# A change to a kernel

A Trainium2 kernel in raw Bass. Each change is traced through the code before it is run; then its result is given, and at the end why.

## The inputs

From the reference program:

~~~python
kernel_name = 'mk_seq_postln_d1_jaxref_r4_a4bc7a'
~~~

The reference program's inputs, by name, type and shape:

~~~text
L0_attn_x: float32 [8, 2048, 256]
L0_attn_W_in: float32 [256, 1024]
L0_attn_conv_w: float32 [512, 1, 4]
L0_attn_conv_b: float32 [512]
L0_attn_W_xproj: float32 [512, 33]
L0_attn_A_log: float32 [512, 16]
L0_attn_D: float32 [512]
L0_attn_W_out: float32 [512, 256]
L0_ffn_w_gate: float32 [704, 256]
L0_ffn_w_up: float32 [704, 256]
L0_ffn_w_down: float32 [256, 704]
~~~

## The kernel

This version passes the check below. Parts that the changes do not touch are left out, as marked.

~~~python
from contextlib import ExitStack
import concourse.bass as bass
from concourse import mybir
ALU = mybir.AluOpType
ACT = mybir.ActivationFunctionType
AX_X = mybir.AxisListType.X
F32 = mybir.dt.float32
F32R = mybir.dt.float32r
BF16 = mybir.dt.bfloat16
P = 128
TPS = 4
ST = TPS * P
EPS = 1e-5
QB = 16
TWO22 = 4194304.0
TIE = 1.0 - 2.0 ** -24
HALF_STEP = 1.5 * TWO22
def at_least(eng, sem, value):
    if isinstance(value, int) and value <= 0:
        return
    eng.wait_ge(sem, value)
def capped(value, top):
    return min(value, top) if isinstance(value, int) else value
def block_kernel(nc, x, x_t, W_in, conv_w, conv_b, W_xproj, D_skip, W_out, w_gate, w_up, w_down, out):
    B, L, DM = x.shape
    DI = W_in.shape[1] // 2
    NS = (W_xproj.shape[1] - 1) // 2
    NX = W_xproj.shape[1]
    KC = conv_w.shape[2]
    FF = w_gate.shape[0]
    KM = DM // P
    NB = DI // P
    SPS = L // ST
    NSUP = B * SPS
    NT = NSUP * TPS
    FC = FF // P
    FR = FF - FC * P
    H3 = 3 * NS
    QX = DM // QB
    QH = FF // QB
# ... lines 41 to 44 left out
    with ExitStack() as ctx:
        def sb(name, shape, dt=F32):
            return ctx.enter_context(nc.sbuf_tensor(name, shape, dt))
        def sem(name):
            return ctx.enter_context(nc.semaphore(name))
# ... lines 50 to 59 left out
        dsk = sb("dsk", [P, NB])
# ... lines 61 to 63 left out
        szr = sb("szr", [P, NB, SPS, ST])
        xcr = sb("xcr", [P, NB, SPS, ST])
        ctr = sb("ctr", [H3, SPS, ST], F32R)
        r1 = sb("r1", [P, TPS, DM])
        xin = sb("xin", [P, KM, ST])
        xt_hi = sb("xt_hi", [P, KM, ST], F32R)
        xt_lo = sb("xt_lo", [P, KM, ST], F32R)
# ... lines 71 to 82 left out
        hcat = sb("hcat", [H3, DI], F32R)
# ... lines 84 to 104 left out
        pgu = ctx.enter_context(nc.psum_tensor("pgu", [P, 3 * 512], F32))
        pa = ctx.enter_context(nc.psum_tensor("pa", [P, 512], F32))
        pb = ctx.enter_context(nc.psum_tensor("pb", [P, 512], F32))
        pc = ctx.enter_context(nc.psum_tensor("pc", [P, 512], F32))
        pd = ctx.enter_context(nc.psum_tensor("pd", [P, 512], F32))
        pe_ = ctx.enter_context(nc.psum_tensor("pe_", [P, 512], F32))
# ... lines 111 to 123 left out
        xin_landed = sem("xin_landed")
        xt_h = sem("xt_h")
        xt_l = sem("xt_l")
# ... lines 127 to 133 left out
        xc_saved = [sem("xc_saved0"), sem("xc_saved1")]
# ... lines 135 to 137 left out
        ssm_added = sem("ssm_added")
        z_pe = sem("z_pe")
        z_ready = sem("z_ready")
# ... lines 141 to 148 left out
        h_ready = sem("h_ready")
        ct_pe = sem("ct_pe")
        ct_ready = sem("ct_ready")
        y_pe = sem("y_pe")
        yd_done = sem("yd_done")
        g_ready = sem("g_ready")
        xres_landed = [sem("xres_landed0"), sem("xres_landed1")]
        o_pe = sem("o_pe")
# ... lines 157 to 187 left out
        NWEIGHTS = 7
        flat_sz = szr[:, :, :, :].rearrange("p a b c -> p (a b c)")
        flat_xc = xcr[:, :, :, :].rearrange("p a b c -> p (a b c)")
        GW = (FC + 1) * DM
# ... lines 192 to 198 left out
        GQ = GW // QB
# ... lines 200 to 206 left out
        W_DONE = {(half, n): count for half, n, count in W_STEPS}
        def blocks(ap):
            return ap.rearrange("p (n k) -> p n k", k=QB)
        def spread(ap):
            return ap.unsqueeze(2).broadcast_to([P, ap.shape[1], QB])
        def walk(body, fori, last=1):
            for s in range(2):
                body(-SPS, s, -1, s)
            with fori(2, SPS) as s:
                body(-SPS, s, -1, s)
            for s in range(SPS):
                body(s, s + SPS, 0, s)
            with fori(1, B - last) as b:
                for s in range(SPS):
                    body(b * SPS + s, b * SPS + s + SPS, b, s)
            for b in range(B - last, B):
                for s in range(SPS):
                    body(b * SPS + s, b * SPS + s + SPS, b, s)
            for s in range(2):
                body(NSUP + s, NSUP + SPS + s, B, s)
        def wait_apart(eng, *waits):
            waits = [(sm, v if isinstance(v, int) else eng.to_reg(v)) for sm, v in waits
                     if not (isinstance(v, int) and v <= 0)]
            eng.wait_ge(id_ready, 2)
            for sm, v in waits:
                eng.wait_ge(sm, v)
        def exists(number, top=NT):
            return not isinstance(number, int) or 0 <= number < top
        def ring_place(s, j):
            if j > 0:
                return j - 1, s
            return NB - 1, ((s + SPS - 1) % SPS if isinstance(s, int) else s - 1)
        def late_y(j, s):
            return j == 0 and isinstance(s, int) and s == 0
        def tail_here(j, s, sg):
            return exists(sg - 1, NSUP) and j == (0 if late_y(0, s) else 1)
        block = ctx.enter_context(nc.Block())
        @block.sync
        def _(q):
            for raw, w in ((raw_g, w_gate), (raw_u, w_up)):
                v = raw.rearrange("p (c k) -> p c k", c=FC + 1)
                q.dma_start(v[:, 0:FC, :], w[0:FC * P, :].rearrange("(c p) k -> p c k", p=P))\
                    .then_inc(gu_landed, 16)
                q.dma_start(v[0:FR, FC, :], w[FC * P:FF, :]).then_inc(gu_landed, 16)
            q.dma_start(raw_in.rearrange("p (k n) -> p k n", k=KM),
                        W_in.rearrange("(k p) n -> p k n", p=P)).then_inc(w_landed, 16)
            q.dma_start(raw_d.rearrange("p (m k) -> p m k", m=KM),
                        w_down.rearrange("(m p) k -> p m k", p=P)).then_inc(w_landed, 16)
            q.dma_start(wout[:, :, :], W_out.rearrange("(c p) n -> p c n", p=P)).then_inc(w_landed, 16)
            q.dma_start(wxp[:, :, :], W_xproj.rearrange("(c p) n -> p c n", p=P)).then_inc(w_landed, 16)
            q.dma_start(cw[:, :, :], conv_w.rearrange("(c p) a k -> p c (a k)", p=P)).then_inc(w_landed, 16)
            with nc.allow_non_contiguous_dma(reason="512 values, once"):
                q.dma_start(cb[:, :], conv_b.rearrange("(c p) -> p c", p=P)).then_inc(w_landed, 16)
                q.dma_start(dsk[:, :], D_skip.rearrange("(c p) -> p c", p=P)).then_inc(w_landed, 16)
            q.dma_start(xin[:, :, :], xcols[0]).then_inc(xin_landed, 16)
            def body(i, sg, b, s):
                for j in range(TPS):
                    u, w = 4 * sg + j, 4 * i + j
                    v, to, tz = u - 1, w - 4, w - 8
                    if exists(to + 1):
                        at_least(q, r_done, to)
                        q.dma_start(xres[:, (j + 1) % 2, :], xtile[to + 1])\
                            .then_inc(xres_landed[(j + 1) % 2], 16)
                    if j == 1 and exists(sg, NSUP) and not (isinstance(sg, int) and sg == NSUP - 1):
                        q.wait_ge(xt_h, 2 * sg + 2)
                        q.wait_ge(xt_l, 2 * sg + 2)
                        q.dma_start(xin[:, :, :], xcols[sg + 1]).then_inc(xin_landed, 16)
                    if exists(v):
                        jb, sb_ = ring_place(s, j)
                        wait_apart(q, (xc_ready, v + 1), (yd_done, w))
                        q.dma_start(xcr[:, jb, sb_, :], xcs[:, jb % 2, :]).then_inc(xc_saved[jb % 2], 16)
                    if exists(tz):
                        q.wait_ge(out_ready, tz + 1)
                        q.dma_start(of[tz], outb[:, j % 2, :]).then_inc(out_saved[j % 2], 16)
            walk(body, q.Fori, last=2)
            for k in range(2):
                q.wait_ge(out_saved[k], 16 * (NT // 2))
        @block.gpsimd
        def _(pool):
# ... lines 286 to 294 left out
            for n, width in enumerate(W_WIDTH):
                pool.wait_ge(wq_link, W_DONE[2, n])
                pool.tensor_tensor(blocks(quant_w[n][:, 0:width]), blocks(w_big[n][:, 0:width]),
                                   spread(w_small[n][1][:, 0:width // QB]), ALU.mult).then_inc(wq_ready, 1)
            def gate(i, j, s, w):
                pool.wait_ge(yd_done, w + 1)
                pool.wait_ge(z_ready, w + 1)
                pool.tensor_tensor(g[:, s % 2, j, :], g[:, s % 2, j, :], szr[:, j, s, :], ALU.mult)\
                    .then_inc(g_ready, 1)
            def body(i, sg, b, s):
                for j in range(TPS):
                    u, w = 4 * sg + j, 4 * i + j
                    v, to, tx, tg, td, tz = u - 1, w - 4, w - 5, w - 6, w - 7, w - 8
                    p1, p2 = exists(sg, NSUP), exists(i, NSUP)
                    if p2 and not late_y(j, s):
                        gate(i, j, s, w)
                    if p1:
                        wait_apart(pool, (conv, 2 * u))
                        if isinstance(s, int) and s == 0:
                            pool.memset(xps[:, 0:KC - 1], 0.0).then_inc(hist_set, 1)
                        else:
                            pool.tensor_copy(xps[:, 0:KC - 1], hist[:, j, :]).then_inc(hist_set, 1)
                    if exists(tx):
                        pool.wait_ge(xq_link, 6 * tx + 6)
                        at_least(pool, xq_pe, tx)
                        pool.tensor_tensor(blocks(xv[:, :]), blocks(xnq[:, :]), spread(qsx[:, 1, :]),
                                           ALU.mult).then_inc(xprod_done, 1)
                    if j == 0 and exists(v):
                        st = sg - 1
                        wait_apart(pool, (ssm_added, 4 * st + 4), (ct_pe, st))
                        c_in = ssm[:, :, 1 + NS:NX]
                        c2 = ccat[:, :, :].rearrange("p t (a n) -> p t a n", a=3)
                        pool.tensor_copy(c2[:, :, 0, :].bitcast(F32R), c_in)
                        pool.tensor_copy(c2[:, :, 2, :].bitcast(F32R), c_in).then_inc(cc_hi, 1)
                        pool.wait_ge(cc_hi, st + 1)
                        pool.tensor_tensor(c2[:, :, 1, :].bitcast(F32R), c_in, c2[:, :, 0, :], ALU.subtract)\
                            .then_inc(cc_ready, 1)
                    if exists(to):
                        wait_apart(pool, (mv1_done, to + 1), (r1_ready, to))
                        pool.tensor_scalar(rs1[:, :], mv1[:, 1:2], EPS, None, ALU.add).then_inc(rs1_eps, 1)
                        pool.wait_ge(rs1_eps, to + 1)
                        pool.tensor_tensor(rs1[:, :], rs1[:, :], nhalf[:, :], ALU.pow).then_inc(rs1_done, 1)
                        wait_apart(pool, (rs1_done, to + 1))
                        pool.tensor_scalar(nm1[:, :], mv1[:, 0:1], rs1[:, :], -1.0, ALU.mult, ALU.mult)\
                            .then_inc(nm1_done, 1)
                    if p1:
                        wait_apart(pool, (hist_set, u + 1), (xp_copied, u + 1))
                        pool.tensor_copy(hist[:, j, :], xps[:, ST:ST + KC - 1])
                        wait_apart(pool, (first_tap, u + 1))
                        pool.tensor_tensor(acc[:, :], acc[:, :], tap0[:, :], ALU.add).then_inc(tap_done, 1)
                    if exists(tg):
                        pool.wait_ge(hq_link, 6 * tg + 6)
                        pool.tensor_tensor(blocks(hbuf[:, FF:2 * FF]), blocks(hnq[:, :]),
                                           spread(qsh[:, 1, :]), ALU.mult).then_inc(hprod_done, 1)
                    if exists(td):
                        wait_apart(pool, (mv2_done, td + 1), (out_ready, td))
                        pool.tensor_scalar(rs2[:, :], mv2[:, 1:2], EPS, None, ALU.add).then_inc(rs2_eps, 1)
                        pool.wait_ge(rs2_eps, td + 1)
                        pool.tensor_tensor(rs2[:, :], rs2[:, :], nhalf[:, :], ALU.pow).then_inc(rs2_done, 1)
                        wait_apart(pool, (rs2_done, td + 1))
                        pool.tensor_scalar(nm2[:, :], mv2[:, 0:1], rs2[:, :], -1.0, ALU.mult, ALU.mult)\
                            .then_inc(nm2_done, 1)
                    if p2 and late_y(j, s):
                        gate(i, j, s, w)
            walk(body, pool.Fori)
        def weight_groups():
            groups = []
            for n, base in ((0, 0), (1, FF)):
                for k in range(KM):
                    rows = [(c, P if c < FC else FR) for c in range(FC + 1)]
                    for part in (rows[0:4], rows[4:]):
                        pieces = [(quant_w[n][0:m, c * DM + k * P:c * DM + (k + 1) * P], m)
                                  for c, m in part]
                        width = sum(m for _, m in part)
                        lo = base + part[0][0] * P
                        groups.append((P, pieces, wgu_hi[:, k, lo:lo + width], wgu_lo[:, k, lo:lo + width]))
            for c in range(FC + 1):
                m = P if c < FC else FR
                pieces = [(quant_w[2][:, h * FF + c * P:h * FF + c * P + m], P) for h in range(KM)]
                groups.append((m, pieces, wd_hi[0:m, c, :], wd_lo[0:m, c, :]))
            return groups
        W_GROUPS = weight_groups()
        W_NEEDS = [1] * 4 + [2] * 4 + [3] * (FC + 1)
        @block.tensor
        def _(pe):
# ... lines 380 to 392 left out
            def split_product(bank, n, pairs):
                for m, (lhsT, rhs) in enumerate(pairs):
                    mm = pe.matmul(bank, lhsT, rhs, start=(m == 0), stop=(m == len(pairs) - 1))
                return mm
            def y_product(j, s, b, i, w, ssm_before):
                wait_apart(pe, (h_ready, b + 1), (ct_ready, i + 1), (yd_done, w), (ssm_added, ssm_before))
                pe.matmul(pc[:, :], hcat[:, j * P:(j + 1) * P], ctr[:, s, :], start=True, stop=True)\
                    .then_inc(y_pe, 1)
            def projection(bank, cols):
                return split_product(bank, ST, [(win_hi[:, k, cols], xt_hi[:, k, :]) for k in range(KM)]
                                     + [(win_hi[:, k, cols], xt_lo[:, k, :]) for k in range(KM)]
                                     + [(win_lo[:, k, cols], xt_hi[:, k, :]) for k in range(KM)])
            def z_product(j, s, u, sg):
                at_least(pe, z_ready, u)
                if j == 0:
                    pe.wait_ge(xt_l, 2 * sg + 2)
                projection(pb[:, :], slice(DI + j * P, DI + (j + 1) * P)).then_inc(z_pe, 1)
            def partial_state(sg, y_before):
                pe.wait_ge(dB_ready, sg)
                pe.wait_ge(xct_copied, 4 * sg)
                pe.wait_ge(ssm_added, 4 * sg)
                at_least(pe, yd_done, y_before)
                for t in range(TPS):
                    mm = pe.matmul(pc[0:H3, :], dB[:, t, :], xct[:, t, :],
                                   start=(t == 0), stop=(t == TPS - 1))
                mm.then_inc(h_pe, 1)
            def transposed_c(sg, xp_before, xct_before):
                wait_apart(pe, (cc_ready, sg), (xp_copied, xp_before), (xct_copied, xct_before))
                for t in range(TPS):
                    mm = pe.transpose(pa[0:H3, t * P:(t + 1) * P], ccat[:, t, :], ident[:, :])
                mm.then_inc(ct_pe, 1)
            def output_projection(i, j, s, to, td):
                pe.wait_ge(g_ready, 4 * i)
                at_least(pe, hqT_hi, 2 * td + 2)
                at_least(pe, hqT_lo, 2 * td + 2)
                at_least(pe, r_done, to)
                for c in range(NB):
                    mm = pe.matmul(pd[:, 0:DM], g[:, (s + 1) % 2, c, j * P:(j + 1) * P],
                                   wout[:, c, :], start=(c == 0), stop=(c == NB - 1))
                mm.then_inc(o_pe, 1)
            def transposed_x(td, tx):
                pe.wait_ge(xprod_done, tx + 1)
                at_least(pe, hqT_hi, 2 * td + 1)
                at_least(pe, hqT_lo, 2 * td + 1)
                at_least(pe, xqT_lo, tx)
                for c in range(KM):
                    mm = pe.transpose(pe_[:, c * P:(c + 1) * P], xv[:, c * P:(c + 1) * P], ident[:, :])
                mm.then_inc(xq_pe, 1)
            def transposed_conv(j, jb, sg, u, v, p1):
                pe.wait_ge(xc_ready, v + 1)
                if p1:
                    pe.wait_ge(xp_copied, u + 1)
                if j == 1:
                    at_least(pe, ct_ready, sg)
                for t in range(TPS):
                    mm = pe.transpose(pa[:, t * P:(t + 1) * P], xcs[:, jb % 2, t * P:(t + 1) * P],
                                      ident[:, :])
                mm.then_inc(xct_pe, 1)
            def state_projection(j, jb, s, sg, v, w):
                pe.wait_ge(xc_ready, v + 1)
                at_least(pe, yd_done, w if late_y(j, s) else w + 1)
                at_least(pe, ssm_added, v)
                if j == 1:
                    at_least(pe, h_added, sg)
                for t in range(TPS):
                    mm = pe.matmul(pc[:, t * NX:(t + 1) * NX], xcs[:, jb % 2, t * P:(t + 1) * P],
                                   wxp[:, jb, :], start=True, stop=True)
                mm.then_inc(ssm_pe, 1)
# ... lines 461 to 471 left out
            def gate_and_up(tg):
                pe.wait_ge(xqT_hi, tg + 1)
                pe.wait_ge(xqT_lo, tg + 1)
                at_least(pe, h_done, tg)
                for lo in range(0, 2 * FF, 512):
                    hi_ = min(lo + 512, 2 * FF)
                    pairs = [(xqT[:, k, :], wgu_hi[:, k, lo:hi_]) for k in range(KM)] \
                        + [(xqT[:, k, :], wgu_lo[:, k, lo:hi_]) for k in range(KM)] \
                        + [(xqT[:, KM + k, :], wgu_hi[:, k, lo:hi_]) for k in range(KM)]
                    mm = split_product(pgu[:, lo:hi_], hi_ - lo, pairs)
                mm.then_inc(gu_pe, 1)
            def body(i, sg, b, s):
                for j in range(TPS):
                    u, w = 4 * sg + j, 4 * i + j
                    v, to, tx, tg, td, tz = u - 1, w - 4, w - 5, w - 6, w - 7, w - 8
                    p1, p2 = exists(sg, NSUP), exists(i, NSUP)
                    jb = (j - 1) % NB
                    after_late = j == 1 and late_y(0, s)
                    if p2 and not late_y(j, s) and not after_late:
                        y_product(j, s, b, i, w, capped(v, NT))
                    if exists(tg) and not after_late:
                        gate_and_up(tg)
                    if exists(td):
                        pe.wait_ge(hprod_done, td + 1)
# ... lines 496 to 504 left out
                            mm = pe.transpose(pd[:, (n - 4) * P:(n - 3) * P],
                                              hbuf[:, FF + n * P:FF + (n + 1) * P], ident[:, :])
                        mm.then_inc(hq_pe, 1)
                    if p2 and after_late:
                        y_product(j, s, b, i, w, capped(v, NT))
                    if p1:
                        if j == 0:
                            pe.wait_ge(xt_l, 2 * sg + 2)
                        at_least(pe, xct_copied, v)
                        at_least(pe, xp_copied, u)
                        if j == 1 and late_y(0, s):
                            at_least(pe, ct_ready, sg)
                        projection(pa[:, :], slice(j * P, (j + 1) * P)).then_inc(xp_pe, 1)
                    if not late_y(j, s) and p1:
                        z_product(j, s, u, sg)
                    if j != 1 and exists(v):
                        state_projection(j, jb, s, sg, v, w)
                    if exists(to):
                        output_projection(i, j, s, to, td)
                    if exists(tx):
                        transposed_x(td, tx)
                    if j == 1 and tail_here(j, s, sg):
                        partial_state(sg, w + 1)
                        transposed_c(sg, u + 1, v)
                    if j != 1 and exists(v):
                        transposed_conv(j, jb, sg, u, v, p1)
                    if exists(td):
                        down_projection(to, td)
                    if j == 1 and exists(v):
                        state_projection(j, jb, s, sg, v, w)
                        transposed_conv(j, jb, sg, u, v, p1)
                    if late_y(j, s) and p1:
                        z_product(j, s, u, sg)
                    if j == 0 and tail_here(j, s, sg):
                        partial_state(sg, w)
                        transposed_c(sg, u + 1 if p1 else u, u)
                    if late_y(j, s) and exists(tg + 1):
                        gate_and_up(tg + 1)
                    if p2 and late_y(j, s):
                        y_product(j, s, b, i, w, u)
            walk(body, pe.Fori)
        @block.scalar
        def _(act):
            act.wait_ge(w_landed, 16 * NWEIGHTS)
            act.activation(win_hi[:, :, :].rearrange("p k n -> p (k n)"), raw_in, ACT.Copy).then_inc(win_h, 1)
            for n, width in enumerate(W_WIDTH):
                act.wait_ge(wq_link, W_DONE[1, n])
                act.activation(w_big[n][:, 0:width], quant_w[n][:, 0:width], ACT.Abs, scale=TWO22)\
                    .then_inc(wbig_ready, 1)
            for n, (rows, pieces, hi, _) in enumerate(W_GROUPS):
                act.wait_ge(wt_pe, n + 1)
                act.activation(hi, (pa, pb)[n % 2][0:rows, 0:hi.shape[1]], ACT.Copy).then_inc(wt_hi, 1)
            def silu_table():
                act.activation(warm[:, :], ident[:, 0:1], ACT.Silu)
            def silu_z(i, j, s, u, w):
                act.wait_ge(z_pe, u + 1)
                if exists(i, NSUP):
                    act.wait_ge(g_ready, w + 1)
                act.activation(szr[:, j, s, :], pb[:, :], ACT.Silu).then_inc(z_ready, 1)
            def xc_copy(j, jb, v):
                act.wait_ge(xct_pe, v + 1)
                act.activation(xct[:, :, jb * P:(jb + 1) * P],
                               pa[:, :].rearrange("p (t n) -> p t n", t=TPS), ACT.Copy)\
                    .then_inc(xct_copied, 1)
            def c_copy(j, s, sg):
                act.wait_ge(ct_pe, sg)
                act.activation(ctr[:, ring_place(s, 0)[1], :], pa[0:H3, :], ACT.Copy).then_inc(ct_ready, 1)
            def softplus(sg):
                st = sg - 1
                act.wait_ge(ssm_added, 4 * st + 4)
                at_least(act, d_ready, st)
                act.activation(sp[:, 0, :], ssm[:, :, 0], ACT.Abs).then_inc(sp_link, 1)
                act.wait_ge(sp_link, 3 * st + 1)
                act.activation(sp[:, 1, :], sp[:, 0, :], ACT.Exp, scale=-1.0).then_inc(sp_link, 1)
                act.wait_ge(sp_link, 3 * st + 2)
                act.activation(sp[:, 2, :], sp[:, 1, :], ACT.Ln, bias=1.0).then_inc(sp_link, 1)
            def body(i, sg, b, s):
                for j in range(TPS):
                    u, w = 4 * sg + j, 4 * i + j
                    v, to, tx, tg, td, tz = u - 1, w - 4, w - 5, w - 6, w - 7, w - 8
                    p1 = exists(sg, NSUP)
                    jb = (j - 1) % NB
                    if j == 0 and p1:
                        act.wait_ge(xin_landed, 16 * (sg + 1))
                        at_least(act, z_pe, u)
                        for k in range(KM):
                            act.activation(xt_hi[:, k, :], xin[:, k, :], ACT.Copy).then_inc(xt_h, 1)
                    if exists(td):
                        act.wait_ge(hq_pe, 2 * td + 1)
                        act.activation(hqT[:, 0:4, :], pe_[:, :].rearrange("p (c n) -> p c n", c=4), ACT.Copy)\
                            .then_inc(hqT_hi, 1)
                        act.wait_ge(hq_pe, 2 * td + 2)
                        act.activation(hqT[:, 4:6, :], pd[:, 0:2 * P].rearrange("p (c n) -> p c n", c=2),
                                       ACT.Copy).then_inc(hqT_hi, 1)
                    if exists(tg):
                        act.wait_ge(gu_pe, tg + 1)
                        at_least(act, hq_link, 6 * tg)
                        act.activation(hbuf[:, 0:FF], pgu[:, 0:FF], ACT.Silu).then_inc(sg_ready, 1)
                    if exists(tx):
                        act.wait_ge(xq_link, 6 * tx + 4)
# ... lines 605 to 615 left out
                        at_least(act, xc_ready, u)
                        act.activation(acc[:, :], pa[:, :], ACT.Identity, bias=cb[:, j:j + 1],
                                       scale=cw[:, j, KC - 1:KC]).then_inc(xp_copied, 1)
                    if not late_y(j, s) and p1:
                        silu_z(i, j, s, u, w)
                    if p1:
                        act.wait_ge(xp_copied, u + 1)
                        act.wait_ge(hist_set, u + 1)
                        act.activation(tap0[:, :], xps[:, 0:ST], ACT.Copy, scale=cw[:, j, 0:1])\
                            .then_inc(first_tap, 1)
                    if exists(tx):
                        act.wait_ge(xq_pe, tx + 1)
                        act.activation(xqT[:, 0:KM, :], pe_[:, 0:DM].rearrange("p (c n) -> p c n", c=KM), ACT.Copy)\
                            .then_inc(xqT_hi, 1)
# ... lines 630 to 645 left out
                        softplus(sg)
                        silu_table()
                        c_copy(j, s, sg)
                    if late_y(j, s) and p1:
                        silu_z(i, j, s, u, w)
                    if exists(to):
                        act.wait_ge(nm1_done, to + 1)
                        act.activation(r1[:, j, :], r1[:, j, :], ACT.Identity, bias=nm1[:, :], scale=rs1[:, :])\
                            .then_inc(r1_ready, 1)
                    if j == 0 and exists(v) and not late_y(j, s):
                        softplus(sg)
                        silu_table()
            walk(body, act.Fori)
        @block.vector
        def _(dve):
            def q_absmax(src, small):
                return dve.tensor_reduce(small[0], blocks(src), AX_X, ALU.max, apply_absolute_value=True)
            def q_scale(small):
                return dve.tensor_scalar(small[1], small[0], 1.0 / 6.0, 1e-12, ALU.mult, ALU.max)
            def q_inverse(small):
                return dve.reciprocal(small[2], small[1])
            def q_divide(src, small, v):
                return dve.scalar_tensor_tensor(blocks(v), blocks(src), -TIE, spread(small[2]),
                                                ALU.mult, ALU.mult)
            def q_add(v, big):
                return dve.scalar_tensor_tensor(v, big, HALF_STEP, v, ALU.max, ALU.add)
            def q_take(v, big, q):
                return dve.scalar_tensor_tensor(q, big, HALF_STEP, v, ALU.max, ALU.subtract)
# ... lines 674 to 680 left out
            def wlink(ins):
                count[0] += 1
                ins.then_inc(wq_link, 1)
                dve.wait_ge(wq_link, count[0])
# ... lines 685 to 702 left out
                    .then_inc(wt_lo, 1)
            small_x = [qsx[:, r, :] for r in range(3)]
            small_h = [qsh[:, r, :] for r in range(3)]
            def y_skip(i, j, s, w):
                dve.wait_ge(y_pe, w + 1)
                dve.wait_ge(xc_saved[j % 2], 16 * (2 * i + j // 2 + 1))
                at_least(dve, o_pe, 4 * i - 4)
                dve.scalar_tensor_tensor(g[:, s % 2, j, :], xcr[:, j, s, :], dsk[:, j:j + 1], pc[:, :],
                                         ALU.mult, ALU.add).then_inc(yd_done, 1)
            def delta_b(sg):
                st = sg - 1
                dve.wait_ge(sp_link, 3 * st + 3)
                dve.scalar_tensor_tensor(delta[:, :], ssm[:, :, 0], 0.0, sp[:, 2, :],
                                         ALU.max, ALU.add).then_inc(d_ready, 1)
                dve.wait_ge(d_ready, st + 1)
                at_least(dve, h_pe, st)
                dve.tensor_tensor(
                    dB[:, :, :].rearrange("p t (a n) -> p t a n", a=3),
                    ssm[:, :, 1:1 + NS].unsqueeze(2).broadcast_to([P, TPS, 3, NS]),
                    delta[:, :].unsqueeze(2).unsqueeze(3).broadcast_to([P, TPS, 3, NS]),
                    ALU.mult).then_inc(dB_ready, 1)
            def add_state(sg, s, b):
                st = sg - 1
                dve.wait_ge(h_pe, st + 1)
                at_least(dve, h_added, st)
                dve.tensor_tensor(hacc[:, :], hacc[:, :], pc[0:H3, :], ALU.add).then_inc(h_added, 1)
                if isinstance(s, int) and s == 0:
                    dve.wait_ge(h_added, st + 1)
                    dve.tensor_scalar(hcat[:, :], hacc[:, :], 1.0 / L, None, ALU.mult)\
                        .then_inc(h_link, 1)
                    dve.wait_ge(h_link, 2 * b + 1)
                    dve.scalar_tensor_tensor(hcat[2 * NS:H3, :], hacc[2 * NS:H3, :], 1.0 / L,
                                             hcat[2 * NS:H3, :], ALU.mult, ALU.subtract)\
                        .then_inc(h_ready, 1)
                    dve.wait_ge(h_ready, b + 1)
                    dve.memset(hacc[:, :], 0.0).then_inc(h_link, 1)
                    dve.wait_ge(h_link, 2 * b + 2)
            def add_projection(j, v, sg):
                dve.wait_ge(ssm_pe, v + 1)
                view = pc[:, 0:TPS * NX].rearrange("p (t n) -> p t n", t=TPS)
                if j == 1:
                    at_least(dve, dB_ready, sg)
                    at_least(dve, cc_ready, sg)
                    dve.tensor_copy(ssm[:, :, :], view).then_inc(ssm_added, 1)
                else:
                    dve.wait_ge(ssm_added, v)
                    dve.tensor_tensor(ssm[:, :, :], ssm[:, :, :], view, ALU.add).then_inc(ssm_added, 1)
            def body(i, sg, b, s):
                for j in range(TPS):
                    u, w = 4 * sg + j, 4 * i + j
                    v, to, tx, tg, td, tz = u - 1, w - 4, w - 5, w - 6, w - 7, w - 8
                    p1, p2 = exists(sg, NSUP), exists(i, NSUP)
                    jb = (j - 1) % NB
                    h = hbuf[:, FF:2 * FF]
                    def tap(k):
                        if not exists(v):
                            return
                        if k == 1:
                            dve.wait_ge(tap_done, v + 1)
                        else:
                            dve.wait_ge(conv, 2 * v + 1)
                        dve.scalar_tensor_tensor(acc[:, :], xps[:, k:k + ST], cw[:, jb, k:k + 1], acc[:, :],
                                                 ALU.mult, ALU.add).then_inc(conv, 1)
                    if j == 0 and p1:
                        for k in range(KM):
                            dve.wait_ge(xt_h, 2 * sg + k + 1)
                            dve.tensor_tensor(xt_lo[:, k, :], xin[:, k, :], xt_hi[:, k, :],
                                              ALU.subtract).then_inc(xt_l, 1)
                    if p2 and not late_y(j, s):
                        y_skip(i, j, s, w)
                    if exists(tx):
                        wait_apart(dve, (r1_ready, tx + 1))
                        q_absmax(r1[:, (j - 1) % TPS, :], small_x).then_inc(xq_link, 1)
# ... lines 776 to 798 left out
                    if exists(tg):
                        dve.wait_ge(sg_ready, tg + 1)
                        at_least(dve, hq_pe, 2 * tg)
                        dve.tensor_tensor(h, hbuf[:, 0:FF], pgu[:, FF:2 * FF], ALU.mult).then_inc(h_done, 1)
                    if exists(tx):
                        dve.wait_ge(xq_link, 6 * tx + 5)
                        q_take(xv[:, :], xbig[:, :], xnq[:, :]).then_inc(xq_link, 1)
                    if j == 1 and tail_here(j, s, sg):
                        delta_b(sg)
                    if exists(tg):
                        dve.wait_ge(h_done, tg + 1)
                        q_absmax(h, small_h).then_inc(hq_link, 1)
                    if j != 1 and exists(v):
# ... lines 812 to 857 left out
                        dve.bn_aggr(mv2[:, :], st2[:, :]).then_inc(mv2_done, 1)
                    if j == 0 and tail_here(j, s, sg):
                        add_state(sg, s, b)
                    if p2 and late_y(j, s):
                        y_skip(i, j, s, w)
            walk(body, dve.Fori)
_INS = ['L0_attn_x', 'L0_attn_W_in', 'L0_attn_conv_w', 'L0_attn_conv_b', 'L0_attn_W_xproj', 'L0_attn_D',
        'L0_attn_W_out', 'L0_ffn_w_gate', 'L0_ffn_w_up', 'L0_ffn_w_down']
def kernel(**inputs):
    import numpy as _np
    import concourse.bacc as _bacc
    from concourse import mybir as _mybir
    from concourse.bass_utils import run_bass_kernel_spmd as _run
    nc = _bacc.Bacc("TRN2", target_bir_lowering=False, num_devices=1)
    arrays, args = {}, []
    for name in _INS:
        a = _np.ascontiguousarray(inputs[name])
        arrays[f"in_{name}_dram"] = a
        args.append(nc.dram_tensor(f"in_{name}_dram", a.shape, _mybir.dt.from_np(a.dtype), kind="ExternalInput").ap())
    xs = inputs['L0_attn_x']
    nb, nl, nd = xs.shape
    x_t = _np.ascontiguousarray(_np.transpose(_np.reshape(xs, (nb, nl // ST, ST, nd // P, P)), (0, 1, 4, 3, 2)))
    arrays["in_x_t_dram"] = x_t
    args.insert(1, nc.dram_tensor("in_x_t_dram", x_t.shape, _mybir.dt.from_np(x_t.dtype), kind="ExternalInput").ap())
    shape = inputs['L0_attn_x'].shape
    args.append(nc.dram_tensor("out_0_dram", shape, _mybir.dt.float32, kind="ExternalOutput").ap())
    block_kernel(nc, *args)
    r = _run(nc, [arrays], core_ids=[0])
    return r.results[0]["out_0_dram"]
~~~

## The check

Each version is built for the chip and then run in the instruction-level simulator with its race detector on. The run must end, and the outputs must be finite and agree with the reference within bounds. A version can fail by a data race, a semaphore race, a deadlock, NaN or inf, wrong values, a read of memory that it has not written, or a refusal by the build. The simulator fills memory that was never written with NaN and refuses most reads of bytes that still belong to an earlier tile.

## Change 1, to the kernel above

~~~diff
--- before.py
+++ after.py
@@ -236,10 +236,15 @@
             if j > 0:
                 return j - 1, s
             return NB - 1, ((s + SPS - 1) % SPS if isinstance(s, int) else s - 1)
-        def late_y(j, s):
-            return j == 0 and isinstance(s, int) and s == 0
+        def seq_start(s):
+            return isinstance(s, int) and s == 0
         def tail_here(j, s, sg):
-            return exists(sg - 1, NSUP) and j == (0 if late_y(0, s) else 1)
+            return exists(sg - 1, NSUP) and j == (0 if seq_start(s) else 1)
+        def y_place(i, j, s, b):
+            jy, sy = ring_place(s, j)
+            if j > 0:
+                return i, jy, sy, b
+            return i - 1, jy, sy, (b - 1 if seq_start(s) else b)
         block = ctx.enter_context(nc.Block())
         @block.sync
         def _(q):
@@ -267,9 +272,9 @@
                         at_least(q, r_done, to)
                         q.dma_start(xres[:, (j + 1) % 2, :], xtile[to + 1])\
                             .then_inc(xres_landed[(j + 1) % 2], 16)
-                    if j == 1 and exists(sg, NSUP) and not (isinstance(sg, int) and sg == NSUP - 1):
-                        q.wait_ge(xt_h, 2 * sg + 2)
-                        q.wait_ge(xt_l, 2 * sg + 2)
+                    if j == 0 and exists(sg, NSUP) and not (isinstance(sg, int) and sg == NSUP - 1):
+                        q.wait_ge(xt_h, sg + 1)
+                        q.wait_ge(xt_l, sg + 1)
                         q.dma_start(xin[:, :, :], xcols[sg + 1]).then_inc(xin_landed, 16)
                     if exists(v):
                         jb, sb_ = ring_place(s, j)
@@ -296,18 +301,20 @@
                 pool.wait_ge(wq_link, W_DONE[2, n])
                 pool.tensor_tensor(blocks(quant_w[n][:, 0:width]), blocks(w_big[n][:, 0:width]),
                                    spread(w_small[n][1][:, 0:width // QB]), ALU.mult).then_inc(wq_ready, 1)
-            def gate(i, j, s, w):
-                pool.wait_ge(yd_done, w + 1)
-                pool.wait_ge(z_ready, w + 1)
-                pool.tensor_tensor(g[:, s % 2, j, :], g[:, s % 2, j, :], szr[:, j, s, :], ALU.mult)\
+            def gate(i, j, s, b, wy):
+                _, jy, sy, _ = y_place(i, j, s, b)
+                pool.wait_ge(yd_done, wy + 1)
+                pool.wait_ge(z_ready, wy + 1)
+                pool.tensor_tensor(g[:, sy % 2, jy, :], g[:, sy % 2, jy, :], szr[:, jy, sy, :], ALU.mult)\
                     .then_inc(g_ready, 1)
             def body(i, sg, b, s):
                 for j in range(TPS):
                     u, w = 4 * sg + j, 4 * i + j
                     v, to, tx, tg, td, tz = u - 1, w - 4, w - 5, w - 6, w - 7, w - 8
-                    p1, p2 = exists(sg, NSUP), exists(i, NSUP)
-                    if p2 and not late_y(j, s):
-                        gate(i, j, s, w)
+                    p1, p2 = exists(sg, NSUP), exists(w - 1)
+                    mid_y = j == 1 and seq_start(s)
+                    if p2 and not mid_y:
+                        gate(i, j, s, b, w - 1)
                     if p1:
                         wait_apart(pool, (conv, 2 * u))
                         if isinstance(s, int) and s == 0:
@@ -319,6 +326,8 @@
                         at_least(pool, xq_pe, tx)
                         pool.tensor_tensor(blocks(xv[:, :]), blocks(xnq[:, :]), spread(qsx[:, 1, :]),
                                            ALU.mult).then_inc(xprod_done, 1)
+                    if p2 and mid_y:
+                        gate(i, j, s, b, w - 1)
                     if j == 0 and exists(v):
                         st = sg - 1
                         wait_apart(pool, (ssm_added, 4 * st + 4), (ct_pe, st))
@@ -354,8 +363,6 @@
                         wait_apart(pool, (rs2_done, td + 1))
                         pool.tensor_scalar(nm2[:, :], mv2[:, 0:1], rs2[:, :], -1.0, ALU.mult, ALU.mult)\
                             .then_inc(nm2_done, 1)
-                    if p2 and late_y(j, s):
-                        gate(i, j, s, w)
             walk(body, pool.Fori)
         def weight_groups():
             groups = []
@@ -394,9 +401,10 @@
                 for m, (lhsT, rhs) in enumerate(pairs):
                     mm = pe.matmul(bank, lhsT, rhs, start=(m == 0), stop=(m == len(pairs) - 1))
                 return mm
-            def y_product(j, s, b, i, w, ssm_before):
-                wait_apart(pe, (h_ready, b + 1), (ct_ready, i + 1), (yd_done, w), (ssm_added, ssm_before))
-                pe.matmul(pc[:, :], hcat[:, j * P:(j + 1) * P], ctr[:, s, :], start=True, stop=True)\
+            def y_product(i, j, s, b, wy, ssm_before):
+                iy, jy, sy, by = y_place(i, j, s, b)
+                wait_apart(pe, (h_ready, by + 1), (ct_ready, iy + 1), (yd_done, wy), (ssm_added, ssm_before))
+                pe.matmul(pc[:, :], hcat[:, jy * P:(jy + 1) * P], ctr[:, sy, :], start=True, stop=True)\
                     .then_inc(y_pe, 1)
             def projection(bank, cols):
                 return split_product(bank, ST, [(win_hi[:, k, cols], xt_hi[:, k, :]) for k in range(KM)]
@@ -405,7 +413,7 @@
             def z_product(j, s, u, sg):
                 at_least(pe, z_ready, u)
                 if j == 0:
-                    pe.wait_ge(xt_l, 2 * sg + 2)
+                    pe.wait_ge(xt_l, sg + 1)
                 projection(pb[:, :], slice(DI + j * P, DI + (j + 1) * P)).then_inc(z_pe, 1)
             def partial_state(sg, y_before):
                 pe.wait_ge(dB_ready, sg)
@@ -448,9 +456,9 @@
                     mm = pe.transpose(pa[:, t * P:(t + 1) * P], xcs[:, jb % 2, t * P:(t + 1) * P],
                                       ident[:, :])
                 mm.then_inc(xct_pe, 1)
-            def state_projection(j, jb, s, sg, v, w):
+            def state_projection(j, jb, s, sg, v, y_before):
                 pe.wait_ge(xc_ready, v + 1)
-                at_least(pe, yd_done, w if late_y(j, s) else w + 1)
+                at_least(pe, yd_done, y_before)
                 at_least(pe, ssm_added, v)
                 if j == 1:
                     at_least(pe, h_added, sg)
@@ -484,12 +492,12 @@
                 for j in range(TPS):
                     u, w = 4 * sg + j, 4 * i + j
                     v, to, tx, tg, td, tz = u - 1, w - 4, w - 5, w - 6, w - 7, w - 8
-                    p1, p2 = exists(sg, NSUP), exists(i, NSUP)
+                    p1, p2 = exists(sg, NSUP), exists(w - 1)
                     jb = (j - 1) % NB
-                    after_late = j == 1 and late_y(0, s)
-                    if p2 and not late_y(j, s) and not after_late:
-                        y_product(j, s, b, i, w, capped(v, NT))
-                    if exists(tg) and not after_late:
+                    mid_y = j == 1 and seq_start(s)
+                    if p2 and not mid_y:
+                        y_product(i, j, s, b, w - 1, capped(v, NT))
+                    if exists(tg):
                         gate_and_up(tg)
                     if exists(td):
                         pe.wait_ge(hprod_done, td + 1)
@@ -505,26 +513,26 @@
                             mm = pe.transpose(pd[:, (n - 4) * P:(n - 3) * P],
                                               hbuf[:, FF + n * P:FF + (n + 1) * P], ident[:, :])
                         mm.then_inc(hq_pe, 1)
-                    if p2 and after_late:
-                        y_product(j, s, b, i, w, capped(v, NT))
                     if p1:
                         if j == 0:
-                            pe.wait_ge(xt_l, 2 * sg + 2)
+                            pe.wait_ge(xt_l, sg + 1)
                         at_least(pe, xct_copied, v)
                         at_least(pe, xp_copied, u)
-                        if j == 1 and late_y(0, s):
+                        if j == 1 and seq_start(s):
                             at_least(pe, ct_ready, sg)
                         projection(pa[:, :], slice(j * P, (j + 1) * P)).then_inc(xp_pe, 1)
-                    if not late_y(j, s) and p1:
+                    if p1 and not mid_y:
                         z_product(j, s, u, sg)
+                    if mid_y and p2:
+                        y_product(i, j, s, b, w - 1, capped(v, NT))
                     if j != 1 and exists(v):
                         state_projection(j, jb, s, sg, v, w)
                     if exists(to):
                         output_projection(i, j, s, to, td)
                     if exists(tx):
                         transposed_x(td, tx)
-                    if j == 1 and tail_here(j, s, sg):
-                        partial_state(sg, w + 1)
+                    if tail_here(j, s, sg) and j == 1:
+                        partial_state(sg, w)
                         transposed_c(sg, u + 1, v)
                     if j != 1 and exists(v):
                         transposed_conv(j, jb, sg, u, v, p1)
@@ -533,15 +541,11 @@
                     if j == 1 and exists(v):
                         state_projection(j, jb, s, sg, v, w)
                         transposed_conv(j, jb, sg, u, v, p1)
-                    if late_y(j, s) and p1:
+                    if mid_y and p1:
                         z_product(j, s, u, sg)
-                    if j == 0 and tail_here(j, s, sg):
+                    if tail_here(j, s, sg) and j == 0:
                         partial_state(sg, w)
                         transposed_c(sg, u + 1 if p1 else u, u)
-                    if late_y(j, s) and exists(tg + 1):
-                        gate_and_up(tg + 1)
-                    if p2 and late_y(j, s):
-                        y_product(j, s, b, i, w, u)
             walk(body, pe.Fori)
         @block.scalar
         def _(act):
@@ -556,11 +560,15 @@
                 act.activation(hi, (pa, pb)[n % 2][0:rows, 0:hi.shape[1]], ACT.Copy).then_inc(wt_hi, 1)
             def silu_table():
                 act.activation(warm[:, :], ident[:, 0:1], ACT.Silu)
-            def silu_z(i, j, s, u, w):
-                act.wait_ge(z_pe, u + 1)
-                if exists(i, NSUP):
-                    act.wait_ge(g_ready, w + 1)
-                act.activation(szr[:, j, s, :], pb[:, :], ACT.Silu).then_inc(z_ready, 1)
+            def silu_z(j, s, v, w):
+                jz, sz = ring_place(s, j)
+                act.wait_ge(z_pe, v + 1)
+                at_least(act, g_ready, w)
+                act.activation(szr[:, jz, sz, :], pb[:, :], ACT.Silu).then_inc(z_ready, 1)
+            def split_x(sg):
+                act.wait_ge(xin_landed, 16 * (sg + 1))
+                at_least(act, z_pe, 4 * sg)
+                act.activation(xt_hi[:, :, :], xin[:, :, :], ACT.Copy).then_inc(xt_h, 1)
             def xc_copy(j, jb, v):
                 act.wait_ge(xct_pe, v + 1)
                 act.activation(xct[:, :, jb * P:(jb + 1) * P],
@@ -571,6 +579,7 @@
                 act.activation(ctr[:, ring_place(s, 0)[1], :], pa[0:H3, :], ACT.Copy).then_inc(ct_ready, 1)
             def softplus(sg):
                 st = sg - 1
+                act.preload_act_table_set("natural_log_exp_and_others")
                 act.wait_ge(ssm_added, 4 * st + 4)
                 at_least(act, d_ready, st)
                 act.activation(sp[:, 0, :], ssm[:, :, 0], ACT.Abs).then_inc(sp_link, 1)
@@ -584,11 +593,7 @@
                     v, to, tx, tg, td, tz = u - 1, w - 4, w - 5, w - 6, w - 7, w - 8
                     p1 = exists(sg, NSUP)
                     jb = (j - 1) % NB
-                    if j == 0 and p1:
-                        act.wait_ge(xin_landed, 16 * (sg + 1))
-                        at_least(act, z_pe, u)
-                        for k in range(KM):
-                            act.activation(xt_hi[:, k, :], xin[:, k, :], ACT.Copy).then_inc(xt_h, 1)
+                    mid_y = j == 1 and seq_start(s)
                     if exists(td):
                         act.wait_ge(hq_pe, 2 * td + 1)
                         act.activation(hqT[:, 0:4, :], pe_[:, :].rearrange("p (c n) -> p c n", c=4), ACT.Copy)\
@@ -596,6 +601,8 @@
                         act.wait_ge(hq_pe, 2 * td + 2)
                         act.activation(hqT[:, 4:6, :], pd[:, 0:2 * P].rearrange("p (c n) -> p c n", c=2),
                                        ACT.Copy).then_inc(hqT_hi, 1)
+                    if exists(v) and not mid_y:
+                        silu_z(j, s, v, w)
                     if exists(tg):
                         act.wait_ge(gu_pe, tg + 1)
                         at_least(act, hq_link, 6 * tg)
@@ -616,13 +623,13 @@
                         at_least(act, xc_ready, u)
                         act.activation(acc[:, :], pa[:, :], ACT.Identity, bias=cb[:, j:j + 1],
                                        scale=cw[:, j, KC - 1:KC]).then_inc(xp_copied, 1)
-                    if not late_y(j, s) and p1:
-                        silu_z(i, j, s, u, w)
                     if p1:
                         act.wait_ge(xp_copied, u + 1)
                         act.wait_ge(hist_set, u + 1)
                         act.activation(tap0[:, :], xps[:, 0:ST], ACT.Copy, scale=cw[:, j, 0:1])\
                             .then_inc(first_tap, 1)
+                    if exists(v) and mid_y:
+                        silu_z(j, s, v, w)
                     if exists(tx):
                         act.wait_ge(xq_pe, tx + 1)
                         act.activation(xqT[:, 0:KM, :], pe_[:, 0:DM].rearrange("p (c n) -> p c n", c=KM), ACT.Copy)\
@@ -646,16 +653,17 @@
                         softplus(sg)
                         silu_table()
                         c_copy(j, s, sg)
-                    if late_y(j, s) and p1:
-                        silu_z(i, j, s, u, w)
                     if exists(to):
                         act.wait_ge(nm1_done, to + 1)
                         act.activation(r1[:, j, :], r1[:, j, :], ACT.Identity, bias=nm1[:, :], scale=rs1[:, :])\
                             .then_inc(r1_ready, 1)
-                    if j == 0 and exists(v) and not late_y(j, s):
+                    if j == 0 and exists(v) and not seq_start(s):
                         softplus(sg)
                         silu_table()
-            walk(body, act.Fori)
+                    if j == 3 and exists(sg + 1, NSUP):
+                        split_x(sg + 1)
+            split_x(0)
+            walk(body, act.Fori, last=2)
         @block.vector
         def _(dve):
             def q_absmax(src, small):
@@ -703,12 +711,16 @@
                     .then_inc(wt_lo, 1)
             small_x = [qsx[:, r, :] for r in range(3)]
             small_h = [qsh[:, r, :] for r in range(3)]
-            def y_skip(i, j, s, w):
-                dve.wait_ge(y_pe, w + 1)
-                dve.wait_ge(xc_saved[j % 2], 16 * (2 * i + j // 2 + 1))
-                at_least(dve, o_pe, 4 * i - 4)
-                dve.scalar_tensor_tensor(g[:, s % 2, j, :], xcr[:, j, s, :], dsk[:, j:j + 1], pc[:, :],
+            def y_skip(i, j, s, b, wy):
+                iy, jy, sy, _ = y_place(i, j, s, b)
+                dve.wait_ge(y_pe, wy + 1)
+                dve.wait_ge(xc_saved[jy % 2], 16 * (2 * iy + jy // 2 + 1))
+                at_least(dve, o_pe, 4 * iy - 4)
+                dve.scalar_tensor_tensor(g[:, sy % 2, jy, :], xcr[:, jy, sy, :], dsk[:, jy:jy + 1], pc[:, :],
                                          ALU.mult, ALU.add).then_inc(yd_done, 1)
+            def rest_of_x(sg):
+                dve.wait_ge(xt_h, sg + 1)
+                dve.tensor_tensor(xt_lo[:, :, :], xin[:, :, :], xt_hi[:, :, :], ALU.subtract).then_inc(xt_l, 1)
             def delta_b(sg):
                 st = sg - 1
                 dve.wait_ge(sp_link, 3 * st + 3)
@@ -751,8 +763,9 @@
                 for j in range(TPS):
                     u, w = 4 * sg + j, 4 * i + j
                     v, to, tx, tg, td, tz = u - 1, w - 4, w - 5, w - 6, w - 7, w - 8
-                    p1, p2 = exists(sg, NSUP), exists(i, NSUP)
+                    p1, p2 = exists(sg, NSUP), exists(w - 1)
                     jb = (j - 1) % NB
+                    mid_y = j == 1 and seq_start(s)
                     h = hbuf[:, FF:2 * FF]
                     def tap(k):
                         if not exists(v):
@@ -763,13 +776,8 @@
                             dve.wait_ge(conv, 2 * v + 1)
                         dve.scalar_tensor_tensor(acc[:, :], xps[:, k:k + ST], cw[:, jb, k:k + 1], acc[:, :],
                                                  ALU.mult, ALU.add).then_inc(conv, 1)
-                    if j == 0 and p1:
-                        for k in range(KM):
-                            dve.wait_ge(xt_h, 2 * sg + k + 1)
-                            dve.tensor_tensor(xt_lo[:, k, :], xin[:, k, :], xt_hi[:, k, :],
-                                              ALU.subtract).then_inc(xt_l, 1)
-                    if p2 and not late_y(j, s):
-                        y_skip(i, j, s, w)
+                    if p2 and not mid_y:
+                        y_skip(i, j, s, b, w - 1)
                     if exists(tx):
                         wait_apart(dve, (r1_ready, tx + 1))
                         q_absmax(r1[:, (j - 1) % TPS, :], small_x).then_inc(xq_link, 1)
@@ -805,6 +813,8 @@
                         q_take(xv[:, :], xbig[:, :], xnq[:, :]).then_inc(xq_link, 1)
                     if j == 1 and tail_here(j, s, sg):
                         delta_b(sg)
+                    if p2 and mid_y:
+                        y_skip(i, j, s, b, w - 1)
                     if exists(tg):
                         dve.wait_ge(h_done, tg + 1)
                         q_absmax(h, small_h).then_inc(hq_link, 1)
@@ -858,9 +868,10 @@
                         dve.bn_aggr(mv2[:, :], st2[:, :]).then_inc(mv2_done, 1)
                     if j == 0 and tail_here(j, s, sg):
                         add_state(sg, s, b)
-                    if p2 and late_y(j, s):
-                        y_skip(i, j, s, w)
-            walk(body, dve.Fori)
+                    if j == 3 and exists(sg + 1, NSUP):
+                        rest_of_x(sg + 1)
+            rest_of_x(0)
+            walk(body, dve.Fori, last=2)
 _INS = ['L0_attn_x', 'L0_attn_W_in', 'L0_attn_conv_w', 'L0_attn_conv_b', 'L0_attn_W_xproj', 'L0_attn_D',
         'L0_attn_W_out', 'L0_ffn_w_gate', 'L0_ffn_w_up', 'L0_ffn_w_down']
 def kernel(**inputs):
~~~

### Trace

1. Inventory, in diff order.
- Helpers: `late_y` becomes `seq_start`; `y_place` maps a step to the y one place behind.
- Sync: the next `xin` load moves to j=0, with waits on `xt_h` and `xt_l` at sg+1.
- Pool: `gate` works on w-1 (`g`, `szr`, `g_ready`), after xprod when j=1, s=0.
- Tensor: `y_product` on w-1 (`pc`, `hcat`, `ctr`); `z_product` is late only at j=1, s=0; the early `gate_and_up` is gone; the `yd_done` thresholds change.
- Scalar: `silu_z` runs on v; `split_x` is one ACTIVATE at the end of j=3; `preload_act_table_set` is new; last=2.
- Vector: `y_skip` on w-1, `rest_of_x` at the end of j=3, last=2.

2. Does the y mapping name the right tile? At (i=0, s=0, j=0), w-1=-1 and `exists` is false. At j=1, `ring_place` gives (0,0) with i=0, wy=0. At (i=1, s=1, j=0) it gives (3,0), iy=0, wy=3. At (i=SPS, s=0, j=0) it gives (3,SPS-1), iy=SPS-1, and b-1. The drain body (NSUP, s=0, j=0) has w-1=NT-1, by=B-1, so `h_ready` B and `ct_ready` NSUP are awaited, both reachable. Then j=1 has w-1=NT and stops. Each y occurs exactly once.

3. Can `ctr` be overwritten before y for j=3 reads it? For s≥1 that y issues at j=0; `c_copy` follows `transposed_c` at j=1, behind `partial_state(sg, w)`, which waits `yd_done` ≥ w. With w=4i+1 this covers y 4i, later than 4i-1. For s=0 the tail runs at j=0 with `yd_done` ≥ 4i, covering y 4i-1. Both reads have finished.

4. `hcat` has the same question. `add_state` at s=0, j=0 waits `h_pe`, raised after the wait `yd_done` ≥ 4i. The old batch's last y is finished, and the new batch's first y at j=1 waits `h_ready` b+1.

5. `pc` is one bank shared by y, projections and state. `state_projection` waits `yd_done` ≥ w, so y w-1 has been drained. The next y, at the next step, waits `ssm_added` ≥ v, which covers the preceding projection. At j=1, s≥1 the order is y, partial state (`yd_done` w, `ssm_added` 4sg), projection (`h_added` sg). At s=0 the partial state ends j=0, and y at j=1 waits `h_ready`, after Vector read `pc`. In the last batch, s≥1, no tail exists and `capped` holds the threshold at NT. Every handover of the bank has a wait.

6. `szr`: `silu_z` for v writes place (j-1, s), the place y w-1 uses, since v-(w-1) is 4·SPS steps of the ring. It waits `g_ready` ≥ w, raised by gate w-1, the last reader. The gate needs `z_ready` ≥ w, long met by the older lap. The bank `pb` is guarded by `z_pe` v+1 and by `z_ready` ≥ u before the next z. The last silu, v=NT-1, runs at sg=NSUP, j=0 because `exists(v)` holds there.

7. `xcr`: the save waits `yd_done` ≥ w and `xc_ready` v+1; the reader of the old contents is y w-1. `y_skip` waits `xc_saved` at 16*(2iy+jy//2+1), the same count for tile (iy,jy) as before. `g`: y for iy waits `o_pe` ≥ 4iy-4, so the supertile iy-2 that used this parity has been read. `output_projection` waits `g_ready` 4i; gate 4i-1 now comes at (i,0), ahead of it in dependence only, and PE's own y precedes it. No starvation arises there.

8. Input split. `split_x(sg+1)` waits `xin_landed` 16*(sg+2) and `z_pe` ≥ 4sg+4. Load sg+1 issues at sync (sg, j=0) after `xt_h`, `xt_l` ≥ sg+1, both from the end of step (sg-1, j=3), or from the calls with 0. The z at j=3 follows both projections, and the Trainium skill's TensorE page says matmuls complete in program order, so `z_pe` also covers the pa projection's reads of `xt_hi` and `xt_lo`. `rest_of_x` waits `xt_h`, raised after that wait. The counts per supertile fell from 2 to 1 on both semaphores, and every printed threshold is now sg+1.

9. Does `split_x` ever wait on itself? z at 4sg+3 needs `z_ready` 4sg+3, from silu of v=4sg+2 near the start of Scalar's j=3 step. That needs gate w-1, y w-1: each is at the start of its own engine's step. No circle.

10. Loop limits: with register b, `exists(sg+1, NSUP)` is always true. With last=2 the highest loop b is B-3, so sg+1 is at most NSUP-SPS. The B-2 pass uses integers, where sg=NSUP-1 is stopped. Sync already walks with last=2, so the split is sound for this B.

11. The j=1, s=0 order is the tightest. PE: gate_and_up, hq transposes, pa projection, y, state projection, late z. Vector reaches `y_skip` after `q_take` and the h product; it needs `sg_ready`, for which Scalar needs `hq_pe` and `gu_pe`, both ahead of y on PE. Pool reaches gate after hist (`conv` 2u) and xprod (`xq_link` 6tx+6, the q_take). Scalar reaches `silu_z` after tap0, needing `hist_set`, which Pool raises before gate. Late z needs `z_ready` u, from that silu. Neither y nor `y_skip` waits for Pool's gate of this step, so the chain runs forward. Some of Vector's taps sit in left-out body lines, but tap0 required the same `hist_set` and `conv` before the change.

12. Removed early `gate_and_up(tg+1)`: now each tg with `exists(tg)` is issued exactly once, at its own step, with `h_done` ≥ tg from the previous step. At s=0, j=0 and j=1 both are issued, none twice.

13. `szr` with a register `s-1` is the indexing `xcr` already has. `preload_act_table_set("natural_log_exp_and_others")` names a set the Trainium skill's ScalarE page lists as holding exp and ln; the same page says that cheap functions such as Abs are in every set. It touches no data. Whether the builder has this call is not shown.

14. Weighing: no printed access lacks an ordering wait and the counts close at both ends. The riskiest new access is `split_x` overwriting `xt_hi`, closed by `at_least(act, z_pe, 4 * sg)`. What remains is the preload call and the left-out waits. A pass is the forecast.

Verdict before the run: it passes the check (chance of passing: 83 in 100).

### Result

The version passed the check. It also gave the right result on a Trainium2 chip.

## Why change 1 passed

A near version deadlocked:

~~~text
DeadlockException: Deadlock detected!
simulate(): machine quiescent with 6 timeline(s) still parked — deadlock:
  The program has branches, so an instruction said to be still to come may never run.
  Core 0: ACT is stuck at I-10314 (RegisterAlu, just before kernel.py:571): xin_landed (Sem113) is 512 and must be >= 528. Everything found on this core that adds to it has run; SP I-781 (DMACopy, kernel.py:278) is the last in program order.
  Core 0: DVE is stuck at I-13465 (TensorTensor, kernel.py:723): xt_h (Sem114) is 32 and must be >= 33. ACT I-9464 (Activation, kernel.py:571) adds 1 on each pass of its loop, and ACT is stuck in that loop at I-10314; 3 more instructions would add to it.
[cut]
~~~

From that version to this one:

~~~diff
--- before.py
+++ after.py
@@ -664,5 +664,5 @@
                         split_x(sg + 1)
             split_x(0)
-            walk(body, act.Fori)
+            walk(body, act.Fori, last=2)
         @block.vector
         def _(dve):
@@ -872,5 +872,5 @@
                         rest_of_x(sg + 1)
             rest_of_x(0)
-            walk(body, dve.Fori)
+            walk(body, dve.Fori, last=2)
 _INS = ['L0_attn_x', 'L0_attn_W_in', 'L0_attn_conv_w', 'L0_attn_conv_b', 'L0_attn_W_xproj', 'L0_attn_D',
         'L0_attn_W_out', 'L0_ffn_w_gate', 'L0_ffn_w_up', 'L0_ffn_w_down']
~~~

The easiest place to break was the end of the batch loop. The change adds `if j == 3 and exists(sg + 1, NSUP):` before `split_x(sg + 1)` and `rest_of_x(sg + 1)`. In code, `exists` returns true for anything that is not an int, so inside `fori(1, B - last)` it guards nothing.

With the default last=1, the loop's top batch is B-2. At s=SPS-1 its sg is (B-2)*SPS + SPS-1 + SPS = NSUP-1, so Scalar calls `split_x(NSUP)`. That waits for 16*(NSUP+1) on `xin_landed`, while sync makes NSUP loads. The near version's message fits NSUP=32: `xin_landed` is 512 = 16*32 and must reach 528 = 16*33. Vector is parked in `rest_of_x(NSUP)`, wanting `xt_h` 33 when it is 32.

With `walk(body, act.Fori, last=2)` and the same on Vector, the top loop batch is B-3, so sg+1 is at most NSUP-SPS. Batch B-2 is unrolled with int sg, and there `exists(NSUP, NSUP)` is false. Before the change these engines split `x` for sg itself, never sg+1, so last=1 was enough. Sync, which loads `xcols[sg + 1]`, already walked with last=2. The deciding rule comes from the code; the message confirms it.

The trace in hindsight. The forecast was right. Step 10 decided it: with a register the test is always true, and "sg+1 is at most NSUP-SPS" recounts correctly for last=2. Step 14 named the `xt_hi` overwrite as riskiest; its `z_pe` guard does hold, but the near run shows that the loop limit was the edge, which step 10 had closed. The result settles step 13's doubt about `preload_act_table_set`: the build accepted it. Step 11 leaned in part on left-out body lines for Vector's taps and for the rest of the order; the passing run met no deadlock there.

To carry over. When a loop body starts to work on item sg+1 behind a test that only limits Python ints, compute the largest sg the register loop reaches on every engine that does so, and check that the peeled iterations cover the end.
